# A change to a kernel

A Trainium2 kernel in raw Bass. Each change is traced through the code before it is run; then its result is given, and at the end why.

## The inputs

From the reference program:

~~~python
kernel_name = 'mk_xattn_ffn_d2_seqx_r8_37a8e2'
~~~

The reference program's inputs, by name, type and shape:

~~~text
x: float32 [16, 56, 256]
ctx_1024: float32 [16, 1500, 128]
L0_xattn_Wq: float32 [256, 256]
L0_xattn_bq: float32 [256]
L0_xattn_Wk: float32 [128, 256]
L0_xattn_bk: float32 [256]
L0_xattn_Wv: float32 [128, 256]
L0_xattn_bv: float32 [256]
L0_xattn_Wkv_dca: float32 [128, 512]
L0_xattn_bkv_dca: float32 [512]
L0_xattn_qn_w: float32 [16]
L0_xattn_qn_b: float32 [16]
L0_xattn_kn_w: float32 [16]
L0_xattn_kn_b: float32 [16]
L0_xattn_kn_dca_w: float32 [16]
L0_xattn_kn_dca_b: float32 [16]
L0_xattn_Wo: float32 [256, 256]
L0_xattn_bo: float32 [256]
L0_ffn_input_ids: int32 [4, 128]
L0_ffn_gate_w: float32 [16, 256]
L0_ffn_gate_b: float32 [16]
L0_ffn_W1: float32 [16, 176, 256]
L0_ffn_W3: float32 [16, 176, 256]
L0_ffn_W2: float32 [16, 256, 176]
L0_ffn_Ws1: float32 [176, 256]
L0_ffn_Ws3: float32 [176, 256]
L0_ffn_Ws2: float32 [256, 176]
L1_xattn_Wq: float32 [256, 2048]
L1_xattn_Wk: float32 [128, 2048]
L1_xattn_Wv: float32 [128, 2048]
L1_xattn_Wo: float32 [2048, 256]
L1_xattn_gq: float32 [128]
L1_xattn_gk: float32 [128]
L1_ffn_w_gate: float32 [832, 256]
L1_ffn_w_up: float32 [832, 256]
L1_ffn_w_down: float32 [256, 832]
~~~

## The kernel

This version passes the check below. Parts that the changes do not touch are left out, as marked.

~~~python
from contextlib import ExitStack
import numpy as np
import concourse.bass as bass
# ... lines 4 to 9 stand in the diff
ACT = mybir.ActivationFunctionType
X = mybir.AxisListType.X
P = 128
B, NQ, D = 16, 56, 256
C, H = 128, 16
HQ = H * NQ
HALF = HQ // 2
SEQ, DCA = 1500, 16
NK = 12
TT = 2 * NQ
NT = B // 2
T = B * NQ
HD0, HD1 = D // H, 128
E, CAP, FF = 16, 128, 176
FI = 832
FT = 7
LASTF = FI - 6 * P
KR1 = SEQ - (NK - 1) * P
KR0 = KR1 - DCA
RING = 4
MAGIC = 12582912.0
class Shared:
    pass
# ... lines 33 to 49 stand in the diff
        kd = wd[:, :].rearrange("p (h d) -> p h d", h=H)
        bkd = g.bkdrow[0:1, :].rearrange("p (h d) -> p h d", h=H)
# ... lines 52 to 58 stand in the diff
            sp.dma_start(wall[:, 2048:2304], g.a["L0_Wk"]).then_inc(w_in, 16)
# ... lines 60 to 90 stand in the diff
                    pe.matmul(slot[2][0:DCA, 512:768], g.ones[0:1, 0:DCA], g.bkdrow[0:1, :],
                              start=False, stop=True).then_inc(dca_prod, 1)
        @block.scalar
        def _(act):
# ... lines 95 to 116 stand in the diff
            heads_of = [(km, k0, P), (bkm, bk0, 1), (kmd, kd, P), (bkmd, bkd, 1)]
            for mean, w, _ in heads_of:
                dve.tensor_reduce(mean[:, :], w, X, ALU.add).then_inc(cent, 1)
            dve.memset(g.rk[:, :, :, :], 1.0).then_inc(cent, 1)
            dve.wait_ge(cent, 5)
# ... lines 122 to 154 stand in the diff
        st, mv, rs = sb("st", [TT, NT, 6]), sb("mv", [TT, NT, 2]), sb("rs", [TT, NT])
        ps = [ctx.enter_context(nc.psum_tensor(f"{name}_ps{i}", [P, 512], F32)) for i in range(4)]
        stats, std, xn_ready = g.sem(f"{name}_stats"), g.sem(f"{name}_std"), g.sem(f"{name}_xn_ready")
        tr, copied = g.sem(f"{name}_tr"), g.sem(f"{name}_copied")
        block = ctx.enter_context(nc.Block())
        @block.vector
        def _(dve):
            for t in range(NT):
                dve.bn_stats(st[:, t, :], g.x[:, t, :]).then_inc(stats, 1)
            dve.wait_ge(stats, NT)
            for t in range(NT):
                dve.bn_aggr(mv[:, t, :], st[:, t, :]).then_inc(stats, 1)
            dve.wait_ge(stats, 2 * NT)
            dve.tensor_scalar(rs[:, :], mv[:, :, 1], 1e-5, None, ALU.add).then_inc(std, 1)
            dve.wait_ge(std, 2)
            dve.reciprocal(rs[:, :], rs[:, :]).then_inc(std, 1)
            dve.wait_ge(std, 3)
            for t in range(NT):
                dve.tensor_scalar(g.xn[:, t, :], g.x[:, t, :], mv[:, t, 0:1], rs[:, t:t + 1],
                                  ALU.subtract, ALU.mult).then_inc(xn_ready, 1)
            for n in range(0, 4, 2):
                dve.wait_ge(tr, n + 1)
                dve.tensor_copy(g.xnT[:, n // 2, 0:HALF], ps[n][:, 0:HALF]).then_inc(copied, 1)
        @block.scalar
        def _(act):
            act.wait_ge(std, 1)
            act.activation(rs[:, :], rs[:, :], ACT.Sqrt).then_inc(std, 1)
            for n in range(1, 4, 2):
                act.wait_ge(tr, n + 1)
                act.activation(g.xnT[:, n // 2, HALF:T], ps[n][:, 0:HALF], ACT.Copy).then_inc(copied, 1)
        @block.tensor
        def _(pe):
            for n in range(4):
                k, half = n // 2, n % 2
                pe.wait_ge(xn_ready, 4 * half + 4)
                for t in range(4):
                    mm = pe.transpose(ps[n][:, t * TT:(t + 1) * TT],
                                      g.xn[:, 4 * half + t, k * P:(k + 1) * P], g.ident[0:TT, 0:TT])
                mm.then_inc(tr, 1)
def phase_queries(nc, g, layer):
    with ExitStack() as ctx:
        sb = lambda n, s, d=F32: ctx.enter_context(nc.sbuf_tensor(f"q{layer}_{n}", s, d))
        groups = H if layer else 2
        wq = [sb(f"wq{i}", [P, 2, P]) for i in range(2)]
        qT, sq, rq = sb("qT", [P, T]), sb("sq", [P, T]), sb("rq", [P, T])
        qn = [sb(f"qn{i}", [P, T]) for i in range(2)]
        ps = [ctx.enter_context(nc.psum_tensor(f"q{layer}_ps{i}", [P, 2, 512], F32)) for i in range(4)]
        S = lambda n: g.sem(f"q{layer}_{n}")
        if layer:
            wk = [sb(f"wk{i}", [P, C]) for i in range(2)]
            wks = [sb(f"wks{i}", [P, C]) for i in range(2)]
            scale = sb("scale", [P, 3])
            qout = [sb(f"qout{i}", [P, T]) for i in range(2)]
            w_in = [S("w_in0"), S("w_in1")]
# ... lines 209 to 216 left out
            def _(sp):
                with nc.allow_non_contiguous_dma(reason="columns of 128 scales"):
                    sp.dma_start(scale[:, 0:1], g.a["gq"]).then_inc(sc_in, 16)
                    sp.dma_start(scale[:, 1:2], g.a["gk"]).then_inc(sc_in, 16)
                def load(h, i):
                    sp.dma_start(wq[i][:, :, :], g.a["L1_Wq"][h]).then_inc(w_in[i], 16)
                    sp.dma_start(wk[i][:, :], g.a["L1_WkT"][h]).then_inc(w_in[i], 16)
                for i in range(2):
                    load(i, i)
                def store(h, i):
                    sp.wait_ge(out_copied, h + 1)
                    sp.dma_start(g.qdram[1][:, :, bass.ds(h * NQ, NQ)].rearrange("b c q -> c b q"),
                                 qout[i][:, :].rearrange("c (b q) -> c b q", b=B)).then_inc(out_free[i], 16)
                with sp.Fori(0, H // 2 - 1) as u:
                    for i in range(2):
                        store(2 * u + i, i)
                        load(2 * u + i + 2, i)
                for i in range(2):
                    store(H - 2 + i, i)
                for i in range(2):
                    sp.wait_ge(out_free[i], 16 * (H // 2))
            @block.tensor
            def _(pe):
                with pe.Fori(0, H // 2) as u:
                    for i in range(2):
                        h = 2 * u + i
                        pe.wait_ge(w_in[i], 32 * u + 32)
                        pe.wait_ge(qc_ready, h)
                        for half in range(2):
                            for k in range(2):
                                mm = pe.matmul(pq[:, half, 0:HALF], wq[i][:, k, :],
                                               g.xnT[:, k, half * HALF:(half + 1) * HALF],
                                               start=(k == 0), stop=(k == 1))
                        mm.then_inc(q_ready, 1)
                        pe.wait_ge(sq_ready, h + 1)
                        for half in range(2):
                            mm = pe.matmul(psum[:, half, 0:HALF], g.ones[:, :],
                                           sq[:, half * HALF:(half + 1) * HALF], start=True, stop=True)
                        mm.then_inc(sum_ready, 1)
                        pe.wait_ge(qn_ready, h + 1)
                        pe.wait_ge(wk_ready, h + 1)
                        pe.wait_ge(out_copied, h)
                        for half in range(2):
                            mm = pe.matmul(pout[i][:, half, 0:HALF], wks[i][:, :],
                                           qn[i][:, half * HALF:(half + 1) * HALF], start=True, stop=True)
                        mm.then_inc(out_ready, 1)
            @block.scalar
            def _(act):
                with act.Fori(0, H // 2) as u:
                    for i in range(2):
                        h = 2 * u + i
                        act.wait_ge(qc_ready, h + 1)
                        act.wait_ge(sum_ready, h)
                        act.activation(sq[:, :], qT[:, :], ACT.Square).then_inc(sq_ready, 1)
                        act.wait_ge(rq_steps, 3 * h + 1)
                        act.activation(rq[:, :], rq[:, :], ACT.Sqrt).then_inc(rq_steps, 1)
            @block.vector
            def _(dve):
                dve.wait_ge(sc_in, 32)
                dve.tensor_scalar(scale[:, 2:3], scale[:, 0:1], scale[:, 1:2], HD1 ** -0.5,
                                  ALU.mult, ALU.mult).then_inc(sc_ready, 1)
                dve.wait_ge(sc_ready, 1)
                with dve.Fori(0, H // 2) as u:
                    for i in range(2):
                        h = 2 * u + i
                        dve.wait_ge(w_in[i], 32 * u + 32)
# ... lines 283 to 287 left out
                        dve.tensor_scalar(v2(rq), psum[:, :, 0:HALF], 1.0 / HD1, 1e-5, ALU.mult, ALU.add)\
                           .then_inc(rq_steps, 1)
                        dve.wait_ge(rq_steps, 3 * h + 2)
                        dve.reciprocal(rq[:, :], rq[:, :]).then_inc(rq_steps, 1)
# ... lines 292 to 300 left out
        wqa = sb("wqa", [P, 2, D])
        cols = sb("cols", [P, 2, 5])
# ... lines 303 to 313 left out
        block = ctx.enter_context(nc.Block())
# ... lines 315 to 317 left out
        def _(sp):
            sp.dma_start(wk_in[:, :, :, :], g.a["k0T"]).then_inc(in_done, 16)
            sp.dma_start(wqa[:, :, :], g.a["L0_Wq"]).then_inc(in_done, 16)
            sp.dma_start(cols[:, :, :], g.a["cols0"]).then_inc(in_done, 16)
            def store(v, h, m2, i, u):
                sp.wait_ge(copied, m2 + 1)
                sp.dma_start(g.qdram[2 * v][:, :, bass.ds(h * NQ, NQ)].rearrange("b c q -> c b q"),
                             qout[i][:, :].rearrange("c (b q) -> c b q", b=B)).then_inc(stored[i], 16)
            for r in range(4):
                v, half = r // 2, r % 2
                with sp.Fori(0, 4) as u:
                    for i in range(2):
                        store(v, half * 8 + 2 * u + i, r * 8 + 2 * u + i, i, u)
            for n in range(3):
                sp.dma_start(g.bdram[:, n, :].rearrange("b (h q) -> h b q", h=H),
                             parts[:, n, :].rearrange("h (b q) -> h b q", b=B)).then_inc(b_stored, 16)
            sp.dma_start(g.bdram_d.rearrange("b (h q) -> h b q", h=H),
                         bt[:, 1, :].rearrange("h (b q) -> h b q", b=B)).then_inc(b_stored, 16)
            sp.wait_ge(b_stored, 64)
            for i in range(2):
                sp.wait_ge(stored[i], 16 * NL // 2)
        @block.tensor
        def _(pe):
# ... lines 341 to 369 left out
            for r in range(4):
                with pe.Fori(0, 4) as u:
# ... lines 372 to 380 left out
        def _(act):
            for half in range(2):
                act.wait_ge(dve_done, 3 + 6 * half)
                act.activation(sq[:, :], qc[:, :], ACT.Square).then_inc(act_done, 1)
                act.wait_ge(dve_done, 4 + 6 * half)
                act.activation(rq[:, :], rq[:, :], ACT.Sqrt).then_inc(act_done, 1)
        @block.vector
        def _(dve):
# ... lines 389 to 394 left out
            for half in range(2):
                d0 = 6 * half
                dve.wait_ge(pe_done, 2 + 3 * half)
                dve.tensor_scalar(v2(qa), ps[0][:, :, 0:HALF], cols[:, half, 0:1], None, ALU.add)\
# ... lines 399 to 402 left out
                dve.tensor_scalar(v2(rq), ps[2][:, :, 0:HALF], 1.0 / HD0, 1e-6, ALU.mult, ALU.add)\
                   .then_inc(dve_done, 1)
                dve.wait_ge(act_done, 2 + 2 * half)
                dve.reciprocal(rq[:, :], rq[:, :]).then_inc(dve_done, 1)
# ... lines 407 to 409 left out
                dve.tensor_scalar(qs[half][:, :], qc[:, :], cols[:, half, 1:2], cols[:, half, 2:3],
                                  ALU.mult, ALU.add).then_inc(dve_done, 1)
            for v in range(2):
                for half in range(2):
                    ins = dve.tensor_scalar(mkw[:, v, half, :], g.hmask[:, :], cols[:, half, 3 + v:4 + v],
                                            HD0 ** -0.5, ALU.mult, ALU.mult)
# ... lines 416 to 428 left out
            for n in range(3):
                dve.tensor_copy(parts[:, n, :], bt[:, 0, :]).then_inc(b_ready, 1)
                dve.wait_ge(b_ready, 4 + 2 * n)
                dve.tensor_tensor(bt[:, 0, :], bt[:, 0, :], parts[:, n, :], ALU.subtract).then_inc(b_ready, 1)
                dve.wait_ge(b_ready, 5 + 2 * n)
            for r in range(4):
                v, half = r // 2, r % 2
                with dve.Fori(0, 4) as u:
# ... lines 437 to 443 left out
def phase_attention(nc, g, kind):
    nk = 1 if kind == 2 else NK
    rows = lambda j: DCA if kind == 2 else P if j < NK - 1 else (KR1 if kind == 1 else KR0)
    first = SEQ - DCA if kind == 2 else 0
    ncol = DCA if kind == 2 else SEQ
    rp = DCA if kind == 2 else P
    qd, od = g.qdram[kind], g.odram[kind]
    with ExitStack() as ctx:
        sb = lambda n, s, d=F32: ctx.enter_context(nc.sbuf_tensor(f"a{kind}_{n}", s, d))
        two = lambda n, s, d=F32: [sb(f"{n}{i}", s, d) for i in range(2)]
        yT, y1, Q = two("yT", [P, ncol]), two("y1", [rp, nk, C + 1]), two("Q", [P, HQ])
        bias = two("bias", [3, HQ], BF16) if kind == 0 else two("biasd", [1, HQ])
        ones3 = sb("ones3", [3, P], BF16)
        S = two("S", [rp, nk, HQ])
        mx, mb = sb("mx", [P, HQ]), sb("mb", [rp, HQ])
        mcol, diag = sb("mcol", [P, FT]), sb("diag", [P, FT, P])
        rden, on, oT = sb("rden", [P, FT]), sb("on", [P, FT, C]), sb("oT", [P, HQ])
# ... lines 461 to 463 left out
        N = lambda n: g.sem(f"a{kind}_{n}")
        yT_in, y_in, one_set = [N("yT_in0"), N("yT_in1")], [N("y_in0"), N("y_in1")], N("one_set")
# ... lines 466 to 470 left out
        block = ctx.enter_context(nc.Block())
# ... lines 472 to 476 left out
        def steps(eng, step):
            step(0, 0, 0, True, False, False)
            step(1, 0, 1, True, True, False)
            with eng.Fori(0, (B - 2) // 2) as u:
                for i in range(2):
                    step(2 * u + 2 + i, u + 1, i, True, True, True)
            step(B, B // 2, 0, False, True, True)
            step(B + 1, B // 2, 1, False, False, True)
        @block.sync
        def _(sp):
            def load(b, i):
                sp.dma_start(yT[i][:, :], g.a["ctxT"][b, :, first:SEQ]).then_inc(yT_in[i], 16)
                sp.dma_start(Q[i][:, :], qd[b]).then_inc(yT_in[i], 16)
                if kind == 0:
                    sp.dma_start(bias[i][:, :], g.bdram[b]).then_inc(yT_in[i], 16)
                if kind == 2:
                    sp.dma_start(bias[i][:, :], g.bdram_d[bass.ds(b, 1), :]).then_inc(yT_in[i], 16)
            def load_y(b, i):
                n = rows(nk - 1)
                if kind != 2:
                    sp.dma_start(y1[i][:, 0:NK - 1, 0:C],
                                 g.a["ctx"][b, 0:(NK - 1) * P, :].rearrange("(j p) c -> p j c", p=P)).then_inc(y_in[i], 16)
                r0 = first + (nk - 1) * P
                sp.dma_start(y1[i][0:n, nk - 1, 0:C], g.a["ctx"][b, r0:r0 + n, :]).then_inc(y_in[i], 16)
# ... lines 501 to 504 left out
            with sp.Fori(0, (B - 2) // 2) as u:
# ... lines 506 to 511 left out
            sp.wait_ge(stored, 16 * B)
# ... lines 513 to 515 left out
        def _(pe):
            def step(b, pair, i, front, back, out):
                def scores(j):
                    n = rows(j)
                    for half in range(2):
# ... lines 521 to 529 left out
                        cols = slice(half * HALF, (half + 1) * HALF)
                        mm = pe.matmul(ring[r][0:n, 0:HALF], yT[i][:, j * P:j * P + n], Q[i][:, cols],
                                       start=True, stop=(kind == 1))
                        if kind != 1:
                            one = ones3[:, 0:n] if kind == 0 else g.ones[0:1, 0:n]
                            mm = pe.matmul(ring[r][0:n, 0:HALF], one, bias[i][:, cols], start=False, stop=True)
# ... lines 536 to 547 left out
                def transposes_out():
                    pe.wait_ge(on_ready, 3 * (b - 1))
                    for k, (lo, hi) in enumerate(TI):
                        if k == 0:
                            pe.wait_ge(mT_taken, 2 * min(b, B) if is_int(b) else 2 * b)
# ... lines 553 to 558 left out
                if front:
                    pe.wait_ge(yT_in[i], (pair + 1) * LW)
# ... lines 561 to 572 left out
                if front:
# ... lines 574 to 586 left out
                    for half in range(2):
                        r = (USES * i + SC + half) % RING
                        mm = pe.matmul(ring[r][0:rp, 0:HALF], g.ones[:, 0:rp],
# ... lines 590 to 594 left out
        def _(dve):
            dve.memset(ones3[:, :], 1.0).then_inc(one_set, 1)
# ... lines 597 to 602 left out
            def step(b, pair, i, front, back, out):
                for j in range(nk):
                    n = rows(j)
                    if front:
                        for half in range(2):
# ... lines 608 to 611 left out
                            if kind == 2:
                                rk = g.rkd[0:n, b, 8 * half:8 * half + 8]
                            else:
                                rk = g.rk[0:n, b, j, hoff + 8 * half:hoff + 8 * half + 8]
                            dve.tensor_tensor(
                                S[i][0:n, j, half * HALF:(half + 1) * HALF].rearrange("p (h q) -> p h q", h=8),
                                ring[r][0:n, 0:HALF].rearrange("p (h q) -> p h q", h=8),
                                rk.unsqueeze(2).broadcast_to([n, 8, NQ]), ALU.mult).then_inc(s_scaled, 1)
# ... lines 620 to 636 left out
                if back:
# ... lines 638 to 640 left out
                    for k, (lo, hi) in enumerate(OI):
                        den = ob[k][:, 0:(hi - lo) * (C + 1)].rearrange("p (a n) -> p a n", n=C + 1)
                        ins = dve.reciprocal(rden[:, lo:hi], den[:, :, C])
# ... lines 644 to 652 left out
        def _(pool):
            def step(b, pair, i, front, back, out):
                if not back:
                    return
                for j in range(nk):
                    n = rows(j)
                    if j == 0:
                        pool.wait_ge(mb_ready, 2 * b)
                    pool.tensor_tensor(S[1 - i][0:n, j, :], S[1 - i][0:n, j, :], mb[0:n, :], ALU.subtract)\
                        .then_inc(shifted, 1)
            steps(pool, step)
        @block.scalar
        def _(act):
            def step(b, pair, i, front, back, out):
                for j in range(nk):
                    n = rows(j)
                    if back:
                        act.wait_ge(shifted, nk * (b - 1) + j + 1)
                        act.activation(S[1 - i][0:n, j, :], S[1 - i][0:n, j, :], ACT.Exp).then_inc(p_ready, 1)
                    if out and j == min(5, nk - 1):
                        if not (is_int(b) and b == 2):
                            act.wait_ge(stored, 16 * (b - 2))
                        for k, (lo, hi) in enumerate(TI):
                            act.wait_ge(oT_ready, 2 * (b - 2) + k + 1)
                            act.activation(oT[:, lo * P:hi * P], tb[:, 0:(hi - lo) * P], ACT.Copy).then_inc(oT_copied, 1)
                        act.wait_ge(oT_copied, 2 * (b - 1))
                        act.dma_start(od[b - 2], oT[:, :]).then_inc(stored, 16)
                if front:
                    if back:
                        act.wait_ge(shifted, nk * b)
                    for half in range(2):
                        r = (USES * i + SC + half) % RING
                        act.wait_ge(mb_psum, 2 * b + half + 1)
                        act.activation(mb[:, half * HALF:(half + 1) * HALF], ring[r][0:rp, 0:HALF], ACT.Copy)\
                           .then_inc(mb_ready, 1)
            steps(act, step)
def phase_project(nc, g, layer):
    with ExitStack() as ctx:
        sb = lambda n, s, d=F32: ctx.enter_context(nc.sbuf_tensor(f"p{layer}_{n}", s, d))
        V = 1 if layer else 2
        src = [g.odram[1]] if layer else [g.odram[0], g.odram[2]]
        M = sb("M", [P, V * H, D])
        wv = sb("wv", [P, V * H, C])
        wo = sb("wo", [P, H if layer else 2, D])
        NB = B // 2
# ... lines 698 to 701 left out
        N = lambda n: g.sem(f"p{layer}_{n}")
        w_in, ot_in, masked = N("w_in"), [N("ot_in0"), N("ot_in1")], N("masked")
        m_ready, m_copied, acc_ready, added = N("m_ready"), N("m_copied"), N("acc_ready"), N("added")
        sum_ready, back = N("sum_ready"), N("back")
        if not layer:
            v0 = sb("v0", [P, 2, 2, C])
            bv, bvs, bo, bias = sb("bv", [P, 2, 2]), sb("bvs", [P, 2]), sb("bo", [1, D]), sb("bias", [P, 2])
            bias_steps = N("bias_steps")
        block = ctx.enter_context(nc.Block())
        NM = V * H // 2
        @block.sync
        def _(sp):
            if layer:
                sp.dma_start(wv[:, :, :], g.a["L1_WvT"].rearrange("h d c -> d h c")).then_inc(w_in, 16)
                sp.dma_start(wo[:, :, :], g.a["L1_Wo"].rearrange("h d n -> d h n")).then_inc(w_in, 16)
            else:
                sp.dma_start(v0[:, :, :, :], g.a["v0T"]).then_inc(w_in, 16)
                sp.dma_start(wo[:, :, :], g.a["L0_Wo"]).then_inc(w_in, 16)
                sp.dma_start(bv[:, :, :], g.a["bv0"]).then_inc(w_in, 16)
                sp.dma_start(bo[:, :], g.a["bo0"]).then_inc(w_in, 16)
            for n in range(NCH):
                if n >= 2:
                    sp.wait_ge(acc_ready, n - 1)
                half = n % 2
                sp.dma_start(ot[half][:, :, :], src[n // 2][half * NB:(half + 1) * NB].rearrange("b c n -> c b n"))\
                    .then_inc(ot_in[half], 16)
        @block.tensor
        def _(pe):
            pe.wait_ge(w_in, 32 if layer else 64)
            if not layer:
                pe.wait_ge(masked, 1)
                pe.wait_ge(bias_steps, 1)
                for dk in range(2):
                    cols = slice(dk * P, (dk + 1) * P)
                    for half in range(2):
                        pe.matmul(ps[7][:, dk:dk + 1], wo[:, half, cols], bvs[:, half:half + 1],
                                  start=(half == 0), stop=False)
                    mm = pe.matmul(ps[7][:, dk:dk + 1], bo[0:1, cols], g.ones[0:1, 0:1], start=False, stop=True)
                mm.then_inc(bias_steps, 1)
            for m in range(NM):
                if m >= 4:
                    pe.wait_ge(m_copied, m - 3)
                for k in range(2):
                    h = 2 * m + k
                    rhs = wo[:, h, :] if layer else wo[:, (h % H) // 8, :]
                    mm = pe.matmul(ps[m % 4][:, k * D:(k + 1) * D], wv[:, h, :], rhs, start=True, stop=True)
# ... lines 748 to 772 left out
        def _(act):
            for m in range(1, NM, 2):
                act.wait_ge(m_ready, m + 1)
                act.wait_ge(m_copied, m)
                act.activation(M[:, 2 * m:2 * m + 2, :].rearrange("p a n -> p (a n)"), ps[m % 4][:, :], ACT.Copy)\
                    .then_inc(m_copied, 1)
        @block.vector
        def _(dve):
            if not layer:
                dve.wait_ge(w_in, 64)
# ... lines 783 to 787 left out
                dve.tensor_tensor(bvs[:, :], bv[:, 0, :], bv[:, 1, :], ALU.add).then_inc(bias_steps, 1)
# ... lines 789 to 798 left out
            for half in range(2):
                dve.wait_ge(acc_ready, NCH - 1 + half)
                for dk in range(2):
                    dst = sumT[:, dk, half * HALF:(half + 1) * HALF]
                    if layer:
                        dve.tensor_copy(dst, ps[4 + 2 * half + dk][:, 0:HALF]).then_inc(sum_ready, 1)
                    else:
                        dve.tensor_scalar(dst, ps[4 + 2 * half + dk][:, 0:HALF], bias[:, dk:dk + 1], None, ALU.add)\
                           .then_inc(sum_ready, 1)
            for m in range(NT // 2):
                dve.wait_ge(back, m + 1)
                xs = g.x[:, 2 * m:2 * m + 2, :]
                dve.tensor_tensor(xs, xs, ps[m][0:TT, :].rearrange("p (a n) -> p a n", a=2), ALU.add).then_inc(added, 1)
def phase_moe(nc, g):
    SLOTS = E * CAP
    NOE = 99.0
    with ExitStack() as ctx:
        sb = lambda n, s, d=F32: ctx.enter_context(nc.sbuf_tensor(f"m_{n}", s, d))
        N = lambda n: g.sem(f"m_{n}")
        r3 = lambda n: sb(n, [TT, NT, E])
        gw, gb, eid, trash, low = sb("gw", [P, 2, E]), sb("gb", [TT, E]), sb("eid", [TT, E]), \
            sb("trash", [TT, 2, NT]), sb("low", [TT, TT])
# ... lines 821 to 827 left out
        w2 = [sb(f"w2{i}", [P, 2, D]) for i in range(2)]
# ... lines 829 to 831 left out
        yg = sb("yg", [TT, 2 * NT, D])
        ps = [ctx.enter_context(nc.psum_tensor(f"m_ps{i}", [P, 512], F32)) for i in range(8)]
        c_in, w_in, x_in = N("c_in"), [N("w_in0"), N("w_in1")], [N("x_in0"), N("x_in1")]
# ... lines 835 to 842 left out
        block = ctx.enter_context(nc.Block())
        xbuf, ybuf = g.xbuf, g.ybuf
        @block.sync
        def _(sp):
            consts = [(gw, g.a["gw"]), (gb, g.a["gb"]), (eid, g.a["eid"]), (trash, g.a["trash"]), (low, g.a["low"])]
            for dst, src in consts:
                sp.dma_start(dst[tuple(slice(None) for _ in dst.shape)], src).then_inc(c_in, 16)
            def load_w(e, i):
                sp.dma_start(w13[i][:, :, 0, 0:FF], g.a["W1T"][e]).then_inc(w_in[i], 16)
                sp.dma_start(w13[i][:, :, 1, 0:FF], g.a["W3T"][e]).then_inc(w_in[i], 16)
                sp.dma_start(w2[i][:, 0, :], g.a["W2T"][e, 0:P, :]).then_inc(w_in[i], 16)
                sp.dma_start(w2[i][0:FF - P, 1, :], g.a["W2T"][e, P:FF, :]).then_inc(w_in[i], 16)
# ... lines 855 to 868 left out
            with sp.Fori(0, E // 2 - 1) as u:
# ... lines 870 to 877 left out
        def _(pool):
            pool.memset(zero[:, :], 0.0).then_inc(zeroed, 1)
            for i in range(2):
                pool.memset(w13[i][:, :, :, :], 0.0).then_inc(w_zero, 1)
            pool.wait_ge(zero_out, 16 * (SLOTS // 1024))
            pool.wait_ge(steps, 29)
            for t in range(NT):
                for k in range(2):
                    pool.indirect_dma_start(
                        out=xbuf, out_offset=bass.IndirectOffsetOnAxis(ap=su[:, k * NT + t:k * NT + t + 1], axis=0),
                        in_=g.xn[:, t, :], in_offset=None).then_inc(scattered, 16)
            for i in range(2):
                pool.wait_ge(y_stored[i], 16 * (E // 2))
            for t in range(NT):
                for k in range(2):
                    n = k * NT + t
                    pool.indirect_dma_start(
                        out=yg[:, n, :], out_offset=None, in_=ybuf,
                        in_offset=bass.IndirectOffsetOnAxis(ap=gu[:, n:n + 1], axis=0)).then_inc(gathered, 16)
            pool.wait_ge(gathered, 16 * 2 * NT)
        @block.tensor
        def _(pe):
# ... lines 900 to 905 left out
            pe.wait_ge(w_in[0], 64)
# ... lines 907 to 916 left out
            flat = A[:, :, :].rearrange("p t e -> p (t e)")
            pe.matmul(ps[0][0:TT, 0:E], low[:, :], flat[:, 0:E], start=True, stop=True, skip_group_check=True)
            pe.matmul(ps[0][0:TT, E:NT * E], low[:, :], flat[:, E:NT * E], start=True, stop=False,
                      skip_group_check=True)
            for t in reversed(range(NT - 1)):
                mm = pe.matmul(ps[0][0:TT, (t + 1) * E:NT * E].rearrange("p (t e) -> p t e", e=E), g.ones[0:TT, 0:TT],
# ... lines 923 to 928 left out
            for t in range(NT):
                if t >= 2:
                    pe.wait_ge(sh_added, t - 1)
                pe.matmul(ps[5 + t % 2][0:TT, 0:D], hs[:, 0, t * TT:(t + 1) * TT], w2[0][:, 0, :], start=True, stop=False)
                pe.matmul(ps[5 + t % 2][0:TT, 0:D], hs[0:FF - P, 1, t * TT:(t + 1) * TT], w2[0][0:FF - P, 1, :],
                          start=False, stop=True).then_inc(sh_out, 1)
            pe.wait_ge(sh_added, NT)
            with pe.Fori(0, E // 2) as u:
                for k in range(2):
                    e, i = 2 * u + k, 1 - k
                    pe.wait_ge(x_in[i], 16 * u + 16)
                    pe.wait_ge(w_in[i], 64 * u + (128 if k else 64))
# ... lines 941 to 956 left out
                for k in range(2):
# ... lines 958 to 960 left out
                    pe.matmul(ps[4 * k + 3][:, 0:D], he[i][:, 0:P], w2[i][:, 0, :], start=True, stop=False)
                    pe.matmul(ps[4 * k + 3][:, 0:D], he[i][0:FF - P, P:2 * P], w2[i][0:FF - P, 1, :],
                              start=False, stop=True).then_inc(y_psum, 1)
        @block.scalar
        def _(act):
            act.wait_ge(steps, 2)
            act.activation(ex[:, :, :], ab[:, :, :], ACT.Exp, scale=-1.0).then_inc(act_steps, 1)
            for part in range(2):
# ... lines 969 to 974 left out
                if part == 0:
# ... lines 976 to 978 left out
                    act.activation(sc[:, :, :], sc[:, :, :], ACT.Sqrt).then_inc(act_steps, 1)
            with act.Fori(0, E // 2) as u:
# ... lines 981 to 985 left out
                for k in range(2):
# ... lines 987 to 989 left out
                    act.activation(ye[i][:, :], ps[4 * k + 3][:, 0:D], ACT.Copy).then_inc(y_ready, 1)
        @block.vector
        def _(dve):
# ... lines 993 to 1008 left out
            step(dve.tensor_scalar(a3(up), a3(ex), 1.0, None, ALU.add))
            step(dve.tensor_scalar(a3(dd), a3(up), 1.0, 1e-30, ALU.subtract, ALU.max))
            dve.reciprocal(a3(sk), a3(dd)).then_inc(side, 1)
# ... lines 1012 to 1015 left out
            step(dve.tensor_tensor(a3(sk), a3(sk), a3(tmp), ALU.add))
            step(dve.tensor_tensor(a3(sk), a3(sk), a3(ex), ALU.mult))
            step(dve.scalar_tensor_tensor(out=a3(sc), in0=a3(lg), scalar=0.0, in1=a3(sk), op0=ALU.max,
                                          op1=ALU.add))
            dve.wait_ge(act_steps, 3)
            step(dve.tensor_tensor(a3(sk), a3(sc), be(gb[:, :]), ALU.add))
            for k in range(2):
# ... lines 1023 to 1026 left out
                if k == 0:
                    step(dve.tensor_tensor(a3(oh[0]), be(eid[:, :]), bt(ei[:, 0, :]), ALU.is_equal))
                    dve.scalar_tensor_tensor(out=a3(sk), in0=a3(oh[0]), scalar=-3e38, in1=a3(sk), op0=ALU.mult,
                                             op1=ALU.add).then_inc(side, 1)
# ... lines 1031 to 1035 left out
            for k in range(2):
                dve.tensor_tensor(a3(tmp if k else up), a3(oh[k]), a3(sc), ALU.mult).then_inc(side, 1)
                dve.wait_ge(side, 5 + 2 * k)
                dve.tensor_reduce(w[:, k, :], a3(tmp if k else up), X, ALU.add).then_inc(side, 1)
# ... lines 1040 to 1044 left out
            for k in range(2):
                dve.tensor_tensor(a3(tmp if k else up), a3(oh[k]), a3(pos), ALU.mult).then_inc(side, 1)
                dve.wait_ge(side, 9 + 2 * k)
                dve.tensor_reduce(ps_[:, k, :], a3(tmp if k else up), X, ALU.add).then_inc(side, 1)
# ... lines 1049 to 1053 left out
            dve.tensor_tensor(a3(gidx), a3(gidx), a3(base), ALU.add).then_inc(side, 1)
            dve.tensor_tensor(a3(sidx), a3(sidx), a3(trash), ALU.subtract).then_inc(side, 1)
# ... lines 1056 to 1064 left out
            for part in range(2):
                for half in range(2):
# ... lines 1067 to 1069 left out
                    dve.tensor_scalar(e_, e_, 1.0, None, ALU.add).then_inc(side, 1)
                    dve.wait_ge(side, 18 + 2 * n)
                    dve.reciprocal(e_, e_).then_inc(side, 1)
# ... lines 1073 to 1077 left out
            for t in range(NT):
                dve.wait_ge(sh_out, t + 1)
                dve.tensor_tensor(g.x[:, t, :], g.x[:, t, :], ps[5 + t % 2][0:TT, 0:D], ALU.add).then_inc(sh_added, 1)
            with dve.Fori(0, E // 2) as u:
# ... lines 1082 to 1085 left out
                for k in range(2):
                    e, i = 2 * u + k, 1 - k
                    dve.wait_ge(e_exp, e + 1)
                    dve.tensor_scalar(ee[i][:, :], ee[i][:, :], 1.0, None, ALU.add).then_inc(e_steps, 1)
                    dve.wait_ge(e_steps, 3 * e + 1)
                    dve.reciprocal(ee[i][:, :], ee[i][:, :]).then_inc(e_steps, 1)
# ... lines 1092 to 1096 left out
            for t in range(NT):
                for k in range(2):
# ... lines 1099 to 1102 left out
                    dve.scalar_tensor_tensor(out=g.x[:, t, :], in0=yg[:, n, :], scalar=w[:, k, t:t + 1],
                                             in1=g.x[:, t, :], op0=ALU.mult, op1=ALU.add).then_inc(summed, 1)
def phase_bitlinear(nc, g):
    with ExitStack() as ctx:
        sb = lambda n, s, d=F32: ctx.enter_context(nc.sbuf_tensor(f"b_{n}", s, d))
        N = lambda n: g.sem(f"b_{n}")
# ... lines 1109 to 1120 left out
        w_in, wd_zero, sums, w_steps, wsum_psum = N("w_in"), N("wd_zero"), N("sums"), N("w_steps"), N("wsum_psum")
# ... lines 1122 to 1124 left out
        block = ctx.enter_context(nc.Block())
# ... lines 1126 to 1129 left out
        def _(sp):
            sp.dma_start(wf[0][:, :, :], g.a["WgT"]).then_inc(w_in, 16)
            sp.dma_start(wf[1][:, :, :], g.a["WuT"]).then_inc(w_in, 16)
            sp.wait_ge(wd_zero, 1)
            sp.dma_start(wf[2][:, 0:FT - 1, :], g.a["WdT"][0:(FT - 1) * P, :].rearrange("(f p) d -> p f d", p=P))\
              .then_inc(w_in, 16)
            sp.dma_start(wf[2][0:LASTF, FT - 1, :], g.a["WdT"][(FT - 1) * P:FI, :]).then_inc(w_in, 16)
            o = g.out.rearrange("b q d -> (b q) d").rearrange("(t p) d -> p t d", p=TT)
            for half in range(2):
                sp.wait_ge(added, 4 * half + 4)
                sp.dma_start(o[:, 4 * half:4 * half + 4, :], g.x[:, 4 * half:4 * half + 4, :]).then_inc(stored, 16)
            sp.wait_ge(stored, 32)
        @block.gpsimd
        def _(pool):
            pool.memset(wf[2][:, FT - 1, :], 0.0).then_inc(wd_zero, 1)
        @block.tensor
        def _(pe):
            pe.wait_ge(sums, 3)
            pe.matmul(pw[:, 0:3], g.ones[:, :], wabs[:, :], start=True, stop=True).then_inc(wsum_psum, 1)
# ... lines 1149 to 1189 left out
        def _(act):
            with act.Fori(0, NT) as t:
                act.wait_ge(gu_psum, t + 1)
                act.wait_ge(x_steps, 15)
                act.activation(th[:, :], pgu[0][0:TT, 0:FI], ACT.Tanh, scale=sg[:, bass.ds(t, 1)]).then_inc(tanh_ready, 1)
        @block.vector
        def _(dve):
            count = float(FI * D)
            for m in range(3):
                dve.wait_ge(w_in, 64)
                dve.tensor_reduce(wabs[:, m:m + 1], wf[m][:, :, :], mybir.AxisListType.XY, ALU.add,
                                  apply_absolute_value=True).then_inc(sums, 1)
# ... lines 1202 to 1205 left out
            dve.reciprocal(sx[:, :], ma[:, :]).then_inc(x_steps, 1)
# ... lines 1207 to 1213 left out
            dve.tensor_scalar(xq[:, :, :], xq[:, :, :], -128.0, MAGIC, ALU.max, ALU.add).then_inc(sums, 1)
            dve.wait_ge(sums, 4)
            dve.tensor_scalar(xq[:, :, :], xq[:, :, :], MAGIC, None, ALU.subtract).then_inc(x_steps, 1)
# ... lines 1217 to 1219 left out
            dve.reciprocal(wsc[:, :], wm[:, :]).then_inc(w_steps, 1)
            dve.wait_ge(w_steps, 2)
            for m in range(3):
# ... lines 1223 to 1225 left out
                dve.tensor_scalar(w, w, -1.0, MAGIC, ALU.max, ALU.add).then_inc(w_steps, 1)
                dve.wait_ge(w_steps, 3 * m + 4)
                dve.tensor_scalar(wq[m][:, :, :], w, MAGIC, None, ALU.subtract).then_inc(w_steps, 1)
# ... lines 1229 to 1241 left out
            with dve.Fori(0, NT) as t:
# ... lines 1243 to 1245 left out
                dve.scalar_tensor_tensor(out=hh[:, :], in0=th[:, :], scalar=1.0, in1=pgu[0][0:TT, 0:FI],
                                         op0=ALU.add, op1=ALU.mult).then_inc(h_steps, 1)
# ... lines 1248 to 1254 left out
                dve.reciprocal(hm[:, 2:3], hm[:, 1:2]).then_inc(h_steps, 1)
# ... lines 1256 to 1260 left out
                dve.tensor_scalar(hh[:, :], hh[:, :], -128.0, MAGIC, ALU.max, ALU.add).then_inc(h_sc, 1)
                dve.wait_ge(h_sc, 3 * t + 3)
                dve.tensor_scalar(hh[:, :], hh[:, :], MAGIC, None, ALU.subtract).then_inc(h_steps, 1)
# ... lines 1264 to 1271 left out
                dve.scalar_tensor_tensor(out=g.x[:, t, :], in0=pd[0:TT, 0:D], scalar=hm[:, 2:3], in1=g.x[:, t, :],
                                         op0=ALU.mult, op1=ALU.add).then_inc(added, 1)
def phase_setup(nc, g):
    loaded = g.sem("loaded")
    n = 0
    with nc.Block() as block:
        @block.sync
        def _(sp):
            items = [(g.x, g.a["x"]), (g.ident, g.a["ident"]), (g.ones, g.a["ones"]), (g.cen, g.a["cen"]), (g.blk, g.a["blk"]),
                     (g.hmask, g.a["hmask"]), (g.bk0row, g.a["bk0"]), (g.bkdrow, g.a["bkd"])]
            for dst, src in items:
                sp.dma_start(dst[tuple(slice(None) for _ in dst.shape)], src).then_inc(loaded, 16)
            sp.wait_ge(loaded, 16 * len(items))
def build(nc, a, out):
    with ExitStack() as ctx:
        sb = lambda n, s, d=F32: ctx.enter_context(nc.sbuf_tensor(n, s, d))
        g = Shared()
        g.a, g.out = a, out
        g.sem = nc.alloc_semaphore
        g.x, g.xn = sb("x", [TT, NT, D]), sb("xn", [TT, NT, D])
        g.xnT = sb("xnT", [P, 2, T])
        g.rk = sb("rk", [P, B, NK, 2 * H])
        g.rkd = sb("rkd", [DCA, B, H])
        g.ident, g.ones = sb("ident", [P, P]), sb("ones", [P, P])
        g.cen, g.blk, g.hmask = sb("cen", [P, P]), sb("blk", [P, P]), sb("hmask", [P, 8])
        g.bk0row, g.bkdrow = sb("bk0row", [1, D]), sb("bkdrow", [1, D])
# ... lines 1298 to 1315 left out
def laid_out(i):
# ... lines 1317 to 1327 left out
    cols = np.stack([np.stack([bq[s], rep(i["L0_xattn_qn_w"]), rep(i["L0_xattn_qn_b"]),
# ... lines 1329 to 1377 left out
~~~

## The check

Each version is built for the chip and then run in the instruction-level simulator with its race detector on. The run must end, and the outputs must be finite and agree with the reference within bounds. A version can fail by a data race, a semaphore race, a deadlock, NaN or inf, wrong values, a read of memory that it has not written, or a refusal by the build. The simulator fills memory that was never written with NaN and refuses most reads of bytes that still belong to an earlier tile.

## Change 1, to the kernel above

~~~diff
--- before.py
+++ after.py
@@ -4,6 +4,7 @@
 from concourse import mybir
 F32 = mybir.dt.float32
 BF16 = mybir.dt.bfloat16
+F32R = mybir.dt.float32r
 U32 = mybir.dt.uint32
 I32 = mybir.dt.int32
 ALU = mybir.AluOpType
@@ -33,17 +34,22 @@
 def phase_norms(nc, g):
     with ExitStack() as ctx:
         sb = lambda n, s, d=F32: ctx.enter_context(nc.sbuf_tensor(n, s, d))
-        wall = sb("n_wall", [P, 2304])
+        WN = (H * HD1 + D)
+        wall = sb("n_wall", [P, WN])
+        wh, wl = sb("n_wh", [P, WN], F32R), sb("n_wl", [P, WN], F32R)
         yT = [sb(f"n_yT{i}", [P, SEQ]) for i in range(2)]
+        yh, yl = [[sb(f"n_{n}{i}", [P, SEQ], F32R) for i in range(2)] for n in ("yh", "yl")]
         sq = sb("n_sq", [P, 3, 1024])
         km = sb("n_km", [P, H])
         bkm = sb("n_bkm", [1, H])
+        bpart, bparts, ones3 = sb("n_bpart", [1, 3, D], BF16), sb("n_bparts", [3, D], BF16), sb("n_ones3", [3, P], BF16)
         slot = [ctx.enter_context(nc.psum_tensor(f"n_slot{i}", [P, 1024], F32)) for i in range(3)]
         W = [1024, 1024, 256]
         w_in, yT_in = g.sem("n_w_in"), [g.sem("n_yT_in0"), g.sem("n_yT_in1")]
-        w_ready, cent = g.sem("n_w_ready"), g.sem("n_cent")
+        w_ready, cent, w_split = g.sem("n_w_ready"), g.sem("n_cent"), g.sem("n_w_split")
+        b_steps, b_in, y_high, y_split = g.sem("n_b_steps"), g.sem("n_b_in"), g.sem("n_y_high"), g.sem("n_y_split")
         prod, slot_free = g.sem("n_prod"), g.sem("n_slot_free")
-        sq_free, sums = g.sem("n_sq_free"), g.sem("n_sums")
+        sq_free, scaled, rooted, inverted = g.sem("n_sq_free"), g.sem("n_scaled"), g.sem("n_rooted"), g.sem("n_inverted")
         wd, sqd = sb("n_wd", [P, D]), sb("n_sqd", [DCA, D])
         kmd, bkmd = sb("n_kmd", [P, H]), sb("n_bkmd", [1, H])
         dca_prod, dca_taken, dca_sums = g.sem("n_dca_prod"), g.sem("n_dca_taken"), g.sem("n_dca_sums")
@@ -52,7 +58,6 @@
         block = ctx.enter_context(nc.Block())
         k0 = wall[:, 2048:2304].rearrange("p (h d) -> p h d", h=H)
         bk0 = g.bk0row[0:1, :].rearrange("p (h d) -> p h d", h=H)
-        TILES = B * NK
         @block.sync
         def _(sp):
             sp.dma_start(wall[:, 0:2048], g.a["L1_Wk"]).then_inc(w_in, 16)
@@ -60,31 +65,48 @@
             sp.dma_start(wd[:, :], g.a["L0_Wkd"]).then_inc(w_in, 16)
             for i in range(2):
                 sp.dma_start(yT[i][:, :], g.a["ctxT"][i]).then_inc(yT_in[i], 16)
+            sp.wait_ge(b_steps, 6)
+            for n in range(3):
+                sp.dma_start(bparts[n:n + 1, :], bpart[0:1, n, :]).then_inc(b_in, 16)
             with sp.Fori(0, B // 2 - 1) as u:
                 for i in range(2):
                     sp.wait_ge(dca_prod, 2 * u + i + 1)
                     sp.dma_start(yT[i][:, :], g.a["ctxT"][2 * u + 2 + i]).then_inc(yT_in[i], 16)
+            sp.wait_ge(b_in, 48)
+        @block.gpsimd
+        def _(pool):
+            pool.wait_ge(w_in, 48)
+            pool.tensor_copy(wh[:, 0:2048], wall[:, 0:2048]).then_inc(w_split, 1)
+            with pool.Fori(0, B // 2) as u:
+                for i in range(2):
+                    pool.wait_ge(yT_in[i], 16 * u + 16)
+                    pool.wait_ge(y_split, 2 * u + i)
+                    pool.wait_ge(dca_prod, (2 * u + i) - i)
+                    pool.tensor_copy(yh[i][:, :], yT[i][:, :]).then_inc(y_high, 1)
+                    pool.wait_ge(y_high, 2 * u + i + 1)
+                    pool.tensor_tensor(yl[i][:, :], yT[i][:, :], yh[i][:, :], ALU.subtract).then_inc(y_split, 1)
         @block.tensor
         def _(pe):
-            pe.wait_ge(w_in, 48)
-            pe.wait_ge(w_ready, 4)
+            pe.wait_ge(w_split, 4)
+            pe.wait_ge(b_in, 48)
             with pe.Fori(0, B // 2) as u:
                 for i in range(2):
-                    pe.wait_ge(yT_in[i], 16 * u + 16)
+                    pe.wait_ge(y_split, 2 * u + i + 1)
                     for j in range(NK):
                         n = P if j < NK - 1 else KR1
                         tile = (2 * u + i) * NK + j
-                        lhs = yT[i][:, j * P:j * P + n]
+                        high, low = yh[i][:, j * P:j * P + n], yl[i][:, j * P:j * P + n]
                         for s in range(3):
                             pe.wait_ge(slot_free, tile * 3 + s + 1)
                             for c in range(0, W[s], 512):
                                 w = min(512, W[s] - c)
-                                mm = pe.matmul(slot[s][0:n, c:c + w], lhs,
-                                               wall[:, 1024 * s + c:1024 * s + c + w],
-                                               start=True, stop=(s < 2))
+                                cols = slice(1024 * s + c, 1024 * s + c + w)
+                                dst = slot[s][0:n, c:c + w]
+                                pe.matmul(dst, high, wh[:, cols], start=True, stop=False)
+                                pe.matmul(dst, high, wl[:, cols], start=False, stop=False)
+                                mm = pe.matmul(dst, low, wh[:, cols], start=False, stop=(s < 2))
                             if s == 2:
-                                mm = pe.matmul(slot[s][0:n, 0:256], g.ones[0:1, 0:n], g.bk0row[0:1, :],
-                                               start=False, stop=True)
+                                mm = pe.matmul(slot[s][0:n, 0:256], ones3[:, 0:n], bparts[:, :], start=False, stop=True)
                             mm.then_inc(prod, 1)
                     pe.wait_ge(dca_taken, 2 * u + i)
                     pe.matmul(slot[2][0:DCA, 512:768], yT[i][:, SEQ - DCA:SEQ], wd[:, :], start=True, stop=False)
@@ -95,22 +117,21 @@
             act.sem_inc(slot_free, 3)
             with act.Fori(0, B // 2) as u:
                 for i in range(2):
+                    b = 2 * u + i
                     for j in range(NK):
                         n = P if j < NK - 1 else KR1
-                        tile = (2 * u + i) * NK + j
+                        tile = b * NK + j
                         for s in range(3):
                             act.wait_ge(prod, tile * 3 + s + 1)
                             act.wait_ge(sq_free, tile * 3 + s + 1)
                             act.activation(sq[0:n, s, 0:W[s]], slot[s][0:n, 0:W[s]], ACT.Square)\
                                .then_inc(slot_free, 1)
-                    act.wait_ge(dca_prod, 2 * u + i + 1)
-                    act.wait_ge(dca_sums, 2 * u + i)
+                    act.wait_ge(dca_prod, b + 1)
+                    act.wait_ge(dca_sums, b)
                     act.activation(sqd[:, :], slot[2][0:DCA, 512:768], ACT.Square).then_inc(dca_taken, 1)
-            act.wait_ge(sums, 3)
-            act.activation(g.rkd[:, :, :].rearrange("p b h -> p (b h)"),
-                           g.rkd[:, :, :].rearrange("p b h -> p (b h)"), ACT.Sqrt).then_inc(sums, 1)
-            act.activation(g.rk[:, :, :, :].rearrange("p b j h -> p (b j h)"),
-                           g.rk[:, :, :, :].rearrange("p b j h -> p (b j h)"), ACT.Sqrt).then_inc(sums, 1)
+                    act.wait_ge(scaled, 3 * b + 3)
+                    act.activation(g.rk[:, b, :, :], g.rk[:, b, :, :], ACT.Sqrt).then_inc(rooted, 1)
+                    act.activation(g.rkd[:, b, :], g.rkd[:, b, :], ACT.Sqrt).then_inc(rooted, 1)
         @block.vector
         def _(dve):
             dve.wait_ge(w_in, 48)
@@ -122,33 +143,45 @@
             for mean, w, n in heads_of:
                 dve.scalar_tensor_tensor(out=w, in0=mean[:, :, None].broadcast_to([n, H, HD0]),
                                          scalar=-1.0 / HD0, in1=w, op0=ALU.mult, op1=ALU.add).then_inc(w_ready, 1)
+            dve.wait_ge(w_ready, 4)
+            dve.wait_ge(w_split, 1)
+            dve.tensor_tensor(wl[:, 0:2048], wall[:, 0:2048], wh[:, 0:2048], ALU.subtract).then_inc(w_split, 1)
+            dve.tensor_copy(wh[:, 2048:2304], wall[:, 2048:2304]).then_inc(w_split, 1)
+            dve.memset(ones3[:, :], 1.0).then_inc(b_steps, 1)
+            for n in range(3):
+                dve.tensor_copy(bpart[:, n, :], g.bk0row[:, :]).then_inc(b_steps, 1)
+                dve.wait_ge(b_steps, 2 + 2 * n)
+                if n < 2:
+                    dve.tensor_tensor(g.bk0row[:, :], g.bk0row[:, :], bpart[:, n, :], ALU.subtract).then_inc(b_steps, 1)
+                    dve.wait_ge(b_steps, 3 + 2 * n)
+            dve.wait_ge(w_split, 3)
+            dve.tensor_tensor(wl[:, 2048:2304], wall[:, 2048:2304], wh[:, 2048:2304], ALU.subtract).then_inc(w_split, 1)
             dve.sem_inc(sq_free, 3)
             with dve.Fori(0, B // 2) as u:
                 for i in range(2):
+                    b = 2 * u + i
                     for j in range(NK):
                         n = P if j < NK - 1 else KR1
-                        tile = (2 * u + i) * NK + j
+                        tile = b * NK + j
                         for s in range(3):
                             dve.wait_ge(slot_free, tile * 3 + s + 1 + 3)
                             heads = 8 if s < 2 else H
                             dve.tensor_reduce(
-                                g.rk[0:n, 2 * u + i, j, 8 * s:8 * s + heads],
+                                g.rk[0:n, b, j, 8 * s:8 * s + heads],
                                 sq[0:n, s, 0:W[s]].rearrange("p (h d) -> p h d", h=heads),
                                 X, ALU.add).then_inc(sq_free, 1)
-                    dve.wait_ge(dca_taken, 2 * u + i + 1)
-                    dve.tensor_reduce(g.rkd[:, 2 * u + i, :], sqd[:, :].rearrange("p (h d) -> p h d", h=H),
+                    dve.wait_ge(dca_taken, b + 1)
+                    dve.tensor_reduce(g.rkd[:, b, :], sqd[:, :].rearrange("p (h d) -> p h d", h=H),
                                       X, ALU.add).then_inc(dca_sums, 1)
-            dve.wait_ge(sq_free, TILES * 3 + 3)
-            dve.wait_ge(dca_sums, B)
-            r1, r0 = g.rk[:, :, :, 0:H], g.rk[:, :, :, H:2 * H]
-            dve.tensor_scalar(r1, r1, 1.0 / HD1, 1e-5, ALU.mult, ALU.add).then_inc(sums, 1)
-            dve.tensor_scalar(r0, r0, 1.0 / HD0, 1e-6, ALU.mult, ALU.add).then_inc(sums, 1)
-            dve.tensor_scalar(g.rkd[:, :, :], g.rkd[:, :, :], 1.0 / HD0, 1e-6, ALU.mult, ALU.add).then_inc(sums, 1)
-            dve.wait_ge(sums, 5)
-            flatd = g.rkd[:, :, :].rearrange("p b h -> p (b h)")
-            dve.reciprocal(flatd, flatd).then_inc(sums, 1)
-            flat = g.rk[:, :, :, :].rearrange("p b j h -> p (b j h)")
-            dve.reciprocal(flat, flat).then_inc(sums, 1)
+                    dve.wait_ge(sq_free, (b + 1) * NK * 3 + 3)
+                    r1, r0, rd = g.rk[:, b, :, 0:H], g.rk[:, b, :, H:2 * H], g.rkd[:, b, :]
+                    dve.tensor_scalar(r1, r1, 1.0 / HD1, 1e-5, ALU.mult, ALU.add).then_inc(scaled, 1)
+                    dve.tensor_scalar(r0, r0, 1.0 / HD0, 1e-6, ALU.mult, ALU.add).then_inc(scaled, 1)
+                    dve.wait_ge(dca_sums, b + 1)
+                    dve.tensor_scalar(rd, rd, 1.0 / HD0, 1e-6, ALU.mult, ALU.add).then_inc(scaled, 1)
+                    dve.wait_ge(rooted, 2 * b + 2)
+                    dve.reciprocal(g.rk[:, b, :, :], g.rk[:, b, :, :]).then_inc(inverted, 1)
+                    dve.reciprocal(rd, rd).then_inc(inverted, 1)
 def phase_layernorm(nc, g, name):
     with ExitStack() as ctx:
         sb = lambda n, s, d=F32: ctx.enter_context(nc.sbuf_tensor(f"{name}_{n}", s, d))
~~~

### Trace

1. Hunks, in order.
 - Hunk 1 adds `F32R`.
 - Hunk 2 adds `wh`, `wl`, `yh`, `yl` (F32R), `bpart`, `bparts`, `ones3` (BF16) and the semaphores `w_split`, `b_steps`, `b_in`, `y_high`, `y_split`, `scaled`, `rooted`, `inverted`. It drops `sums`.
 - Hunk 3 drops `TILES`.
 - Hunk 4 adds SP copies of `bpart` to `bparts` and a gpsimd block that splits `wall` and `yT`. It also changes PE's waits and turns each product into three F32R matmuls plus a BF16 bias matmul.
 - Hunk 5 moves ScalarE's Sqrt into the loop, per batch.
 - Hunk 6 adds DVE's splits of weights and bias, and moves scaling and reciprocal into the loop.

2. Space. `WN` is 16·128+256 = 2304, as before. The phase holds 9216 (`wall`) + 18432 (`wh`, `wl`) + 12000 (`yT`) + 24000 (`yh`, `yl`) + 12288 (`sq`) + about 4.6 KB of small tiles, near 80.5 KB. The printed globals add about 53 KB, with `g.rk` the largest at 24576. That is near 134 KB against about 208 KiB usable. PSUM is untouched: three slots of two banks each.

3. Removed names. Does any surviving line use `sums` or `TILES` in this phase? All their printed uses sit in removed lines: ScalarE's `wait_ge(sums, 3)`, DVE's `wait_ge(sums, 5)` and `TILES * 3 + 3`. Nothing dangles.

4. `w_split`. Pool waits `w_in` 48, copies `wall[:, 0:2048]` into `wh` and gives 1. DVE waits 1, when only Pool's increment can exist, since its own come later. DVE's `wl[:, 0:2048]` and `wh[:, 2048:2304]` bring it to 3. DVE waits 3 before the second `wl` reads `wh[:, 2048:2304]`, then gives 4. PE waits 4, which needs every one of them. Is the centred `k0` what gets copied? DVE's `wait_ge(w_ready, 4)` stands before the copy, so yes. Pool reads only columns 0:2048, which the centring never writes.

5. PE lost `wait_ge(w_in, 48)` and `wait_ge(w_ready, 4)`. It still reads `wd` and `g.bkdrow` directly. DVE's `w_split` increments come after its waits on `w_in` 48 and `w_ready` 4, so PE inherits both through value 4.

6. Bias chain on `b_steps`: memset of `ones3` gives 1; copy 0 gives 2, wait 2; subtract gives 3, wait 3; copy 1 gives 4, wait 4; subtract gives 5, wait 5; copy 2 gives 6, wait 6. Each read follows the finished write of its data. SP waits 6, then three row copies give `b_in` 48. PE waits the full 48, so which copy finishes first does not matter; this also orders `ones3`. The Trainium skill's DMA page says only the full count means all data has landed, and 48 is the full sum of three. All three rows of `bparts` are written before `bparts[:, :]` is read. `g.bk0row` ends as a residual; no printed line reads it afterwards, though some lines are left out.

7. Pool's loop, first trip b=0, i=0: waits `yT_in[0]` 16, `y_split` 0, `dca_prod` 0; copies to `yh[0]`, `y_high` 1, waits 1, writes `yl[0]`, `y_split` 1. For b=1: `yT_in[1]` 16, `y_split` 1, `dca_prod` (1)-1 = 0; `yh[1]` is fresh. For b=2: `dca_prod` 2, while the overwritten `yh[0]` needs batch 0 finished, which is value 1; stricter than needed. For b=3: `dca_prod` 2, and `yh[1]` needs batch 1 finished, which is exactly 2. For b=14: waits 14, needs 13. For b=15: waits 14, needs 14. PE's matmuls complete in program order, and `dca_prod` sits on the last matmul of a batch, so the high and low reads are over.

8. Can the stricter wait at b=2 lock up? PE's batch 1 needs `y_split` 2, which Pool gave before reaching b=2. PE then needs `dca_taken` 1 from ScalarE. No cycle through Pool arises.

9. `yT` reuse. SP reloads `yT[i]` for batch 2u+2+i after `dca_prod` 2u+i+1. PE reached that after `y_split` 2u+i+1, which Pool gives once both its reads of `yT[i]` are done. PE's own direct read of `yT[i][:, SEQ - DCA:SEQ]` follows Pool's wait on `yT_in[i]`. Both directions are ordered, and no second load on one `yT_in[i]` is in flight during a wait.

10. Matmul groups. For each 512 columns, `start=True` falls on high·wh, then high·wl, then low·wh with stop at s<2; for s=2 the `ones3`·`bparts` matmul stops it. c=0 and c=512 lie in different banks, so no group clears another. Shapes: K=128, n=128 or 92, moving 512 or 256; the bias has K=3. Both operands of each F32R matmul are F32R, produced by Pool or DVE writes in that dtype. The attention phase already mixes an F32 and a BF16 matmul in one group. Dropping low·wl loses a second-order term only. The Trainium skill does not say how many bits float32r keeps; the three-term form and `yT - yh` computed from the stored `yh` suit any rounding there.

11. Pool legality: `tensor_copy` and `tensor_tensor` have only SBUF operands, so GpSimd's lack of PSUM access does not matter. DVE's two-input operations all start at partition 0, the same quadrant, which the Trainium skill's VectorE page asks for.

12. Slot counts. PE's `slot_free` wait of 3·tile+s+1 against an initial 3 needs the previous tile's square of slot s; unchanged. ScalarE's `sq_free` waits likewise.

13. In-loop scaling. After batch 0 `sq_free` can reach 3+36 = 39; DVE waits `(0+1)*12*3+3` = 39. After batch 15 it waits 579 = 3+576. All reductions are then finished, so `r1` and `r0` read settled `rk`. `rd` waits `dca_sums` b+1. `scaled` grows by 3 per batch and ScalarE waits 3b+3: 3, 24 at b=7, 48 at b=15. `rooted` grows by 2, and DVE waits 2b+2: 2, 16, 32. The reciprocals then follow both roots. Rows 92 to 127 of j=11 hold the memset 1.0, ordered by `cent` 5, so there is no NaN; `rkd` is fully written by its reduce.

14. Deadlock between ScalarE and DVE: ScalarE waits `scaled` after giving all 36 squares and `dca_taken` b+1; DVE needs only those. DVE then waits `rooted`, which ScalarE gives directly. Batch b+1 stalls meanwhile and resumes. `inverted` is never waited on, but no later line of the phase reads those slices, and the block ends before the next phase. Next-batch writes hit other `b` slices.

15. Weighing: no unordered access, short count or unwritten read was found. Remaining doubt lies in builder rules on float32r and left-out later uses of `g.bk0row`. The riskiest new access is Pool's rewrite of `yh[i]` under PE's reads, closed by `pool.wait_ge(dca_prod, (2 * u + i) - i)`. The forecast is that the version should pass.

Verdict before the run: it passes the check (chance of passing: 85 in 100).

### Result

The version passed the check.

## Why change 1 passed

A near version failed with a data race:

~~~text
RaceCondition: Single-core race (core 0)
READ(n_bpart) without proper synchronization with prior op WRITE(n_bpart) which is DVE instruction #16, but this READ is only synchronized with DVE instructions through #15. The current op is SDMA packets on HWDGE queue of SP (qSPDynamicHW) engines 0,1,2,3,4,5,6,7,8,9,10,11,12,13,14,15 (#15 on engine 0).
Prior Instruction I-1409 : DVE TensorCopy wait:S[n_b_steps]>=5 out=[dt.bfloat16@n_bpart_set+512:[[768, 1], [1, 256]]] in=[dt.float32@bk0row_set:[[256, 1], [1, 256]]]  update:S[n_b_steps]++1
[cut]
~~~

From that version to this one:

~~~diff
--- before.py
+++ after.py
@@ -66,5 +66,5 @@
             for i in range(2):
                 sp.dma_start(yT[i][:, :], g.a["ctxT"][i]).then_inc(yT_in[i], 16)
-            sp.wait_ge(b_steps, 5)
+            sp.wait_ge(b_steps, 6)
             for n in range(3):
                 sp.dma_start(bparts[n:n + 1, :], bpart[0:1, n, :]).then_inc(b_in, 16)
@@ -76,5 +76,4 @@
         @block.gpsimd
         def _(pool):
-            pool.memset(ones3[:, :], 1.0).then_inc(b_steps, 1)
             pool.wait_ge(w_in, 48)
             pool.tensor_copy(wh[:, 0:2048], wall[:, 0:2048]).then_inc(w_split, 1)
@@ -149,7 +148,8 @@
             dve.tensor_tensor(wl[:, 0:2048], wall[:, 0:2048], wh[:, 0:2048], ALU.subtract).then_inc(w_split, 1)
             dve.tensor_copy(wh[:, 2048:2304], wall[:, 2048:2304]).then_inc(w_split, 1)
+            dve.memset(ones3[:, :], 1.0).then_inc(b_steps, 1)
             for n in range(3):
                 dve.tensor_copy(bpart[:, n, :], g.bk0row[:, :]).then_inc(b_steps, 1)
-                dve.wait_ge(b_steps, 2 + 2 * n) if n else dve.wait_ge(b_steps, 2)
+                dve.wait_ge(b_steps, 2 + 2 * n)
                 if n < 2:
                     dve.tensor_tensor(g.bk0row[:, :], g.bk0row[:, :], bpart[:, n, :], ALU.subtract).then_inc(b_steps, 1)
~~~

The tightest place is the bias chain. On `b_steps` the DVE gives all six increments: one memset of `ones3`, three copies into `bpart`, two subtractions. The third copy, `n = 2`, gives the sixth. `sp.wait_ge(b_steps, 6)` therefore stands for every row of `bpart`, and SP's three DMAs follow it.

The near version also has six increments, the memset's coming from Pool, but waits for 5. That value is reached after the memset, two copies and two subtractions, with the last copy still open. The message names that copy: `DVE TensorCopy wait:S[n_b_steps]>=5`, output at `n_bpart_set+512`, which is 2 × 256 elements, so row 2, incrementing the semaphore once. The SDMA read is ordered only through DVE instruction #15, and the copy is #16. Changing 5 to 6 closes the pair.

The deciding rule comes from code and message: a wait must count the increment of the last compute write it stands for, or of a later compute instruction on that engine, or one given after that write is known finished, as `w_split` 4 is in step 5. Moving the memset to DVE leaves the total at six, and `2 + 2 * n` equals the old conditional for every n, so neither edit explains the race.

After the copies, `pe.wait_ge(b_in, 48)` covers all three, 3 × 16. The DMA page says only the full count means all data has landed. A chip run is not run.

The trace in hindsight. Step 6 decided it: it counted `b_steps` to 6 and tied SP's wait to the third copy, the exact pair on which the near version fails. Step 15 put Pool's rewrite of `yh[i]` first in risk; its wait is correct too, 14 against 13 needed at b=14 and 14 against 14 at b=15.

Step 14's "the block ends before the next phase" assumes that ending a block orders its engines, which no printed line states. Step 6's doubt over `g.bk0row` rests on left-out lines.

For build and simulator, the pass settles that float32r is accepted, that the three-term product meets the bounds, and that later uses of `g.bk0row` do no harm to the checked outputs.

To carry over. When a DMA is made to wait on a counter shared by a chain of copies and subtractions, count every increment and check that the awaited value includes the one from the last write the DMA reads.
